# Pool-side scatter of token rows into the expert regions, with added SBUF scratch and filler work between the indirect DMAs

A Trainium2 kernel in raw Bass, reviewed for correctness before it was run.

## The reference

~~~python
import numpy as np
import jax
import jax.numpy as jnp
def _softmax(x, axis=-1):
    return jax.nn.softmax(x, axis=axis)
def _gelu(x):
    return jax.nn.gelu(x, approximate=True)
def _silu(x):
    return jax.nn.silu(x)
def _sigmoid(x):
    return jax.nn.sigmoid(x)
def _layernorm(x, axis=-1, eps=1e-05):
    m = jnp.mean(x, axis=axis, keepdims=True)
    v = jnp.var(x, axis=axis, keepdims=True)
    return (x - m) / jnp.sqrt(v + eps)
def _scatter_add(tgt, idx, src, axis=0):
    return tgt.at[idx].add(src)
def _segment_sum(src, seg, n):
    return jax.ops.segment_sum(src, seg, n)
kernel_name = 'mk_flamingo_gated_d1_seqx_r8_c4bdaf'
def setup_inputs(seed: int=0):
    np.random.seed(seed)
    _w = jnp.asarray
    def _rec_inputs():
        import jax
        import jax.numpy as jnp
        _rk = jax.random.key(seed)
        x = -0.0003929 + 0.9999 * jax.random.normal(jax.random.fold_in(_rk, 1), (64, 64, 128), jnp.float32)
        _lenS = 64 - jax.random.randint(jax.random.fold_in(_rk, 7), (64,), 0, max(1, 64 // 4) + 1, jnp.int32)
        _lenS2 = 64 - jax.random.randint(jax.random.fold_in(_rk, 8), (64,), 0, max(1, 64 // 4) + 1, jnp.int32)
        _ctx_1024P = jax.random.normal(jax.random.fold_in(_rk, 11), (64, 16, 128), jnp.float32)
        _ctx_1024c = jax.random.dirichlet(jax.random.fold_in(_rk, 511), 0.3 * jnp.ones((16,), jnp.float32), (64, 64))
        _ctx_1024t = jnp.einsum('bsk,bkd->bsd', _ctx_1024c, _ctx_1024P)
        _ctx_1024t = _ctx_1024t * jax.lax.rsqrt(jnp.mean(jnp.square(_ctx_1024t)) + 1e-12) * 0.953939
        ctx_1024 = 2.81802e-05 + 1.00001 * (_ctx_1024t + 0.3 * jax.random.normal(jax.random.fold_in(_rk, 611), (64, 64, 128), jnp.float32))
        _g = jax.random.normal(jax.random.fold_in(_rk, 9001), (2, 1), jnp.float32)
        _g = jnp.sign(_g) * jnp.maximum(jnp.abs(_g), 1.0) + (_g == 0) * 1.0
        g_xattn = _g[0]
        g_ffn = _g[1]
        return (x, ctx_1024, g_xattn, g_ffn)
    x, ctx_1024, g_xattn, g_ffn = _rec_inputs()
    def _L0_xattn_setup():
        import jax, jax.numpy as jnp
        import numpy as np
        B, L, D = (4, 512, 128)
        key = jax.random.key(seed)
        k1, k2 = jax.random.split(key)
        Q = jax.random.normal(k1, (B, L, D), dtype=jnp.float32)
        K = jax.random.normal(k2, (B, L, D), dtype=jnp.float32)
        return {'Q': Q, 'K': K}
    _L0_xattn_all = _L0_xattn_setup()
    _L0_xattn_in = {k: v for k, v in _L0_xattn_all.items() if k in ()}
    del _L0_xattn_all
    def _L0_ffn_setup():
        import jax, jax.numpy as jnp
        import numpy as np
        D_MODEL = 128
        N_EXPERTS = 8
        TOP_K = 2
        HIDDEN = 4 * D_MODEL
        key = jax.random.key(seed)
        ks = jax.random.split(key, 6)
        B, S = (2, 256)
        x = jax.random.normal(ks[0], (B, S, D_MODEL), dtype=jnp.float32)
        shared_w1 = jax.random.normal(ks[1], (HIDDEN, D_MODEL), dtype=jnp.float32) * 0.02
        shared_w2 = jax.random.normal(ks[2], (D_MODEL, HIDDEN), dtype=jnp.float32) * 0.02
        experts_w1 = jax.random.normal(ks[3], (N_EXPERTS, HIDDEN, D_MODEL), dtype=jnp.float32) * 0.02
        experts_w2 = jax.random.normal(ks[4], (N_EXPERTS, D_MODEL, HIDDEN), dtype=jnp.float32) * 0.02
        gate_w = jax.random.normal(ks[5], (N_EXPERTS, D_MODEL), dtype=jnp.float32) * 0.02
        return {'x': x, 'shared_w1': shared_w1, 'shared_w2': shared_w2, 'experts_w1': experts_w1, 'experts_w2': experts_w2, 'gate_w': gate_w}
    _L0_ffn_all = _L0_ffn_setup()
    _L0_ffn_in = {k: v for k, v in _L0_ffn_all.items() if k in ('shared_w1', 'shared_w2', 'experts_w1', 'experts_w2', 'gate_w')}
    del _L0_ffn_all
    return {'x': x, 'ctx_1024': ctx_1024, 'g_xattn': g_xattn, 'g_ffn': g_ffn, 'L0_ffn_shared_w1': _L0_ffn_in['shared_w1'], 'L0_ffn_shared_w2': _L0_ffn_in['shared_w2'], 'L0_ffn_experts_w1': _L0_ffn_in['experts_w1'], 'L0_ffn_experts_w2': _L0_ffn_in['experts_w2'], 'L0_ffn_gate_w': _L0_ffn_in['gate_w']}
def reference(x, ctx_1024, g_xattn, g_ffn, L0_ffn_shared_w1, L0_ffn_shared_w2, L0_ffn_experts_w1, L0_ffn_experts_w2, L0_ffn_gate_w):
    import jax
    import jax.numpy as jnp
    def _L0_xattn_ref(Q, K):
        import jax, jax.numpy as jnp
        import numpy as np
        B, L, D = (4, 512, 128)
        scores = jnp.einsum('btd,bsd->bts', K, K)
        Lq = Q.shape[1]
        mask = jnp.tril(jnp.ones((Lq, Lq), dtype=scores.dtype))
        scores = scores * mask[None, :, :]
        Q_proj = jnp.einsum('bts,bsd->btd', scores, Q)
        return Q + Q_proj
    def _L0_ffn_ref(x, shared_w1, shared_w2, experts_w1, experts_w2, gate_w):
        import jax, jax.numpy as jnp
        import numpy as np
        D_MODEL = 128
        N_EXPERTS = 8
        TOP_K = 2
        HIDDEN = 4 * D_MODEL
        B, S, D = x.shape
        T = B * S
        x_flat = x.reshape(T, D)
        shared = jnp.einsum('td,dh->th', x_flat, shared_w1.T)
        shared = jnp.einsum('th,hd->td', jax.nn.silu(shared), shared_w2.T)
        gate_logits = x_flat @ gate_w.T
        top_k_gates, top_k_idx = jax.lax.top_k(gate_logits, TOP_K)
        top_k_gates = jax.nn.softmax(top_k_gates, axis=1)
        gates = jnp.zeros((T, N_EXPERTS), dtype=x.dtype)
        gates = gates.at[jnp.arange(T)[:, None], top_k_idx].set(top_k_gates)
        h = jnp.einsum('td,ehd->teh', x_flat, experts_w1)
        expert_out = jnp.einsum('teh,edh->ted', jax.nn.silu(h), experts_w2)
        selected = jnp.einsum('ted,te->td', expert_out, gates)
        return (shared + selected).reshape(B, S, D)
    x = x + jnp.tanh(g_xattn[0]) * _L0_xattn_ref(_layernorm(x, axis=-1), ctx_1024)
    x = x + jnp.tanh(g_ffn[0]) * _L0_ffn_ref(_layernorm(x, axis=-1), L0_ffn_shared_w1, L0_ffn_shared_w2, L0_ffn_experts_w1, L0_ffn_experts_w2, L0_ffn_gate_w)
    return x
_drawn_inputs = setup_inputs
def setup_inputs(seed=0):
    import zlib
    import numpy as np
    out = dict(_drawn_inputs(seed))
    spreads = {}
    factors = {'L0_ffn_shared_w1': 24.876,
     'L0_ffn_shared_w2': 21.879,
     'L0_ffn_experts_w1': 32.011,
     'L0_ffn_experts_w2': 28.559,
     'L0_ffn_gate_w': 32.069}
    for name, (base, spread) in spreads.items():
        noise = np.random.default_rng([zlib.crc32(name.encode()), seed]).standard_normal(out[name].shape)
        drawn = base * np.exp(spread * noise) if base else spread * noise
        out[name] = jnp.asarray(drawn.astype(out[name].dtype))
    for name, factor in factors.items():
        out[name] = (out[name] * factor).astype(out[name].dtype)
    return out
~~~

## The kernel before

This version passed the check below.

Parts that the change does not touch are left out, as marked.

~~~python
import concourse.bass as bass
from concourse import mybir
from contextlib import ExitStack
def flamingo_gated_moe(nc, xP, ctxT, g_both, sw1T, sw2T, w1T, w2T, gateT, outP):
    f32 = mybir.dt.float32
    bf16 = mybir.dt.bfloat16
    i32 = mybir.dt.int32
    u32 = mybir.dt.uint32
    ALU = mybir.AluOpType
    ACT = mybir.ActivationFunctionType
    AX = mybir.AxisListType.X
    ds = bass.ds
    P = 128
    S = 64
    D = 128
    T = xP.shape[1]
    H = sw1T.shape[1]
    E = gateT.shape[1]
    K = 2
    TILES = T // P
    HC = H // P
    G = 4
    GROUPS = TILES // G
    GW = G * D
    EPS = 1e-5
    CHOICES = K * TILES
    USED = (K * T + E * (P - 1)) // P
    P_SHIFT = P.bit_length() - 1
    SPARE = USED - K * T // P
    PADS = E + SPARE
    REGION = T + P
    ROW = D + 4
    ID, LATER = D, D + 1
    X_RING = 12
    W_RING = 6
    Y_RING = 8
    UP_SLOTS = 4
    UP_AHEAD = 2
    SET = 4
    SETS = -(-USED // SET)
    T_AHEAD = 5
    UNITS = 2 * HC
    PER_STEP = 7
    LOADS = ((0, 1), (1, 2), (2, 4), (4, 6), (6, 8))
    load_of = [next(i for i, (a, b) in enumerate(LOADS) if a <= g < b) for g in range(GROUPS)]
    stack = ExitStack()
    with stack:
        def sb(name, shape, dt=f32):
            return stack.enter_context(nc.sbuf_tensor(name, shape, dt))
        def sem(name):
            return stack.enter_context(nc.semaphore(name))
        x_dram = nc.dram_tensor("expert_rows", ((E + 1) * REGION, ROW), f32, kind="Internal").ap()
        y_dram = nc.dram_tensor("y_rows", (K * T + PADS * P, D), f32, kind="Internal").ap()
        y_by_token = y_dram[0:K * T, :].rearrange("(p c) d -> p (c d)", p=P)
        xres = sb("xres", [P, T])
        kT = sb("kT", [D, T])
        nT = sb("nT", [D, T])
        n = sb("n", [P, TILES, ROW])
        pad = sb("pad", [P, PADS, ROW])
        sw1 = sb("sw1", [D, H])
        sw2 = sb("sw2", [P, HC * D])
        w2 = sb("w2", [P, E * HC * D])
        w1_ring = sb("w1_ring", [D, W_RING, H])
        gT = sb("gT", [D, E])
        ident = sb("ident", [P, P])
        mask = sb("mask", [P, P])
        ident4 = sb("ident4", [P, G, P], bf16)
        before = sb("before", [P, P], bf16)
        ones = sb("ones", [P, P], bf16)
        expert_row = sb("expert_row", [P, E])
        region_row = sb("region_row", [P, E])
        block_start = sb("block_start", [P, USED])
        tanh_g = sb("tanh_g", [P, 2])
        stats = sb("stats", [P, 2, 2, G, 6])
        mv = sb("mv", [P, GROUPS + 3, 2, G, 2])
        var_eps = sb("var_eps", [P, GROUPS + 3, 2, G])
        rstd = sb("rstd", [P, GROUPS + 3, 2, G])
        shift = sb("shift", [P, GROUPS + 3, 2, G])
        neg_mean = sb("neg_mean", [P, GROUPS + 3, 2, G])
        half_bits = sb("half_bits", [P, 2, G], i32)
        square = sb("square", [P, 2, G])
        minus_half = sb("minus_half", [P, G])
        warm = sb("warm", [P, 512], bf16)
        unused = sb("unused", [P, 2])
        q = sb("q", [P, 2, GW])
        scores = sb("scores", [P, 2, GW])
        sT = sb("sT", [P, 2, HC, GW])
        logit = sb("logit", [P, 2, G, E])
        top = sb("top", [P, TILES, 8])
        top_at = sb("top_at", [P, 2, G, 8], u32)
        expert = sb("expert", [P, TILES, K])
        pick = sb("pick", [P, 2, G, K, E])
        counted = sb("counted", [P, 2, E, G + 1], bf16)
        restart = sb("restart", [P, E, G + 1], bf16)
        so_far = sb("so_far", [P, 2, E, G + 1], bf16)
        where = sb("where", [P, E, G])
        placed = sb("placed", [P, G, K, E])
        slot = sb("slot", [P, TILES, K], i32)
        count_i = sb("count_i", [P, E], i32)
        count = sb("count", [P, E])
        padded = sb("padded", [P, E])
        upto_e = sb("upto_e", [P, E])
        ones_e = sb("ones_e", [P, E])
        gain_e = sb("gain_e", [P, E])
        end_row = sb("end_row", [1, E], i32)
        passed = sb("passed", [P, USED, E])
        gained = sb("gained", [1, USED, E])
        expert_of = sb("expert_of", [P, USED])
        row_f = sb("row_f", [1, USED])
        row_at = sb("row_at", [1, USED], i32)
        weight_at = sb("weight_at", [1, USED], i32)
        gate_e = sb("gate_e", [P, TILES])
        gate_d = sb("gate_d", [P, TILES])
        gate = sb("gate", [P, K, TILES])
        swapped = sb("swapped", [P, TILES])
        part = sb("part", [P, K, TILES])
        gates = sb("gates", [P, K, TILES])
        dest = sb("dest", [P, USED], i32)
        x_ring = sb("x_ring", [P, X_RING, ROW])
        xT = sb("xT", [D, 3, SET * P])
        hT = sb("hT", [P, UP_SLOTS, H])
        y = sb("y", [P, Y_RING, D])
        y_in = [(kT if g < GROUPS // 2 else nT)[:, g % (GROUPS // 2) * K * GW:(g % (GROUPS // 2) + 1) * K * GW]
                .rearrange("p (t k d) -> p t k d", k=K, d=D) for g in range(GROUPS)]
        bank = [stack.enter_context(nc.psum_tensor(f"bank{i}", [P, 512], f32)) for i in range(8)]
        ps_s, ps_q, ps_n = bank[0], bank[1], bank[2]
        ps_logit, ps_pos = bank[3][:, 0:G * E], bank[3][:, G * E:2 * G * E]
        ps_so, ps_sup = [bank[4], bank[7]], [bank[5], bank[6]]
        ps_x, ps_y = [bank[3], bank[1]], [bank[6], bank[7]]
        ps_up = [bank[4], bank[5], bank[0], bank[2]]
        shared = kT
        consts_ready = sem("consts_ready")
        pool_steps = sem("pool_steps")
        g_in = sem("g_in")
        gT_in = sem("gT_in")
        x_in = [sem(f"x_in{i}") for i in range(len(LOADS))]
        ctx_in = [sem(f"ctx_in{i}") for i in range(len(LOADS))]
        sw_in = sem("sw_in")
        w2_in = sem("w2_in")
        tanh_done = sem("tanh_done")
        s_psum = sem("s_psum")
        scores_done = sem("scores_done")
        warm_ready = sem("warm_ready")
        stats1_part = sem("stats1_part")
        stats1_done = sem("stats1_done")
        shift1_done = sem("shift1_done")
        q_done = sem("q_done")
        attn_psum = sem("attn_psum")
        x1_done = sem("x1_done")
        stats2_part = sem("stats2_part")
        stats2_done = sem("stats2_done")
        rstd2_done = sem("rstd2_done")
        shift2_done = sem("shift2_done")
        newton = sem("newton")
        n_done = sem("n_done")
        nT_psum = sem("nT_psum")
        nT_done = sem("nT_done")
        logit_psum = sem("logit_psum")
        logit_read = sem("logit_read")
        route = sem("route")
        top_done = sem("top_done")
        top_at_done = sem("top_at_done")
        so_far_done = sem("so_far_done")
        pos_psum = sem("pos_psum")
        pos_read = sem("pos_read")
        slots_done = sem("slots_done")
        x_scattered = sem("x_scattered")
        count_psum = sem("count_psum")
        end_row_done = sem("end_row_done")
        tables_done = sem("tables_done")
        padded_out = sem("padded_out")
        gap_done = sem("gap_done")
        gate_exp = sem("gate_exp")
        gates_done = sem("gates_done")
        sup_psum = sem("sup_psum")
        sT_done = sem("sT_done")
        sdown_done = sem("sdown_done")
        shared_out = sem("shared_out")
        shared_done = sem("shared_done")
        x_loaded = [sem(f"x_loaded{j}") for j in range(X_RING)]
        scattered = [sem(f"scattered{j}") for j in range(Y_RING)]
        w1_in = [sem(f"w1_in{j}") for j in range(W_RING)]
        xT_psum = sem("xT_psum")
        xT_done = sem("xT_done")
        dest_done = sem("dest_done")
        up_psum = sem("up_psum")
        hT_done = sem("hT_done")
        y_psum = sem("y_psum")
        y_done = sem("y_done")
        y_loaded = [sem(f"y_loaded{g}") for g in range(GROUPS)]
        scaled_done = sem("scaled_done")
        half_done = sem("half_done")
        out_done = sem("out_done")
        stored = sem("stored")
        def at_least(eng, semaphore, value):
            if value > 0:
                eng.wait_ge(semaphore, value)
        def blocks_of(s):
            return range(s * SET, min(USED, (s + 1) * SET))
        def group(g):
            return slice(g * GW, (g + 1) * GW)
        def tile(g, t):
            return slice(g * GW + t * D, g * GW + (t + 1) * D)
        def in_range(g):
            return 0 <= g < GROUPS
        def first(g):
            return g, 1
        def second(g):
            return g + 2, 0
        def units_of(step):
            return range((step - 1) * PER_STEP, min(UNITS * (GROUPS + 1), step * PER_STEP)) if step < GROUPS \
                else range((GROUPS - 1) * PER_STEP, UNITS * (GROUPS + 1))
        block = stack.enter_context(nc.Block())
        @block.sync
        def _(sp):
            for i, (a, b) in enumerate(LOADS):
                sp.dma_start(xres[:, a * GW:b * GW], xP[:, a * GW:b * GW]).then_inc(x_in[i], 16)
                if i == 2:
                    sp.dma_start(sw1[:, :], sw1T).then_inc(sw_in, 16)
                    sp.dma_start(sw2[:, :], sw2T).then_inc(sw_in, 16)
            for half in range(2):
                cols = slice(half * E * H // 2, (half + 1) * E * H // 2)
                sp.dma_start(w2[:, cols], w2T[:, cols]).then_inc(w2_in, 16)
            sp.wait_ge(consts_ready, 3)
            sp.dma_start(x_dram[E * REGION:E * REGION + SPARE * P, :].rearrange("(i p) d -> p i d", p=P), pad[:, E:, :]).then_inc(padded_out, 16)
            end_reg = [sp.alloc_register(f"sp_end{i}") for i in range(2)]
            sp.wait_ge(end_row_done, 1)
            for e in range(E):
                sp.reg_load(end_reg[e % 2], end_row[0:1, e:e + 1])
                at = sp.snap(end_reg[e % 2], min_val=e * REGION, max_val=e * REGION + T)
                sp.dma_start(x_dram[ds(at, P), :], pad[:, e, :]).then_inc(padded_out, 16)
            sp.wait_ge(tables_done, 1)
            weight_reg = [sp.alloc_register(f"sp_weight{i}") for i in range(2)]
            row_reg = [sp.alloc_register(f"sp_row{i}") for i in range(2)]
            def load_w1(b):
                slot_w = b % W_RING
                sp.reg_load(weight_reg[b % 2], weight_at[0:1, b:b + 1])
                at = sp.snap(weight_reg[b % 2], min_val=0, max_val=(E - 1) * H)
                at_least(sp, up_psum, b - W_RING + 1)
                sp.dma_start(w1_ring[:, slot_w], w1T[:, ds(at, H)]).then_inc(w1_in[slot_w], 16)
            def load_x(b):
                j = b % X_RING
                sp.reg_load(row_reg[b % 2], row_at[0:1, b:b + 1])
                at = sp.snap(row_reg[b % 2], min_val=0, max_val=E * REGION + (SPARE - 1) * P)
                at_least(sp, xT_psum, (b - X_RING) // SET + 1)
                at_least(sp, dest_done, b - X_RING + 1)
                sp.dma_start(x_ring[:, j], x_dram[ds(at, P), :]).then_inc(x_loaded[j], 16)
            for b in range(W_RING):
                load_w1(b)
            sp.wait_ge(padded_out, 16 * (E + 1))
            sp.wait_ge(x_scattered, 16 * CHOICES)
            for b in range(X_RING):
                load_x(b)
            for b in range(USED):
                if b + W_RING < USED:
                    load_w1(b + W_RING)
                if b + X_RING < USED:
                    load_x(b + X_RING)
            sp.wait_ge(shared_done, GROUPS)
            for j in range(Y_RING):
                sp.wait_ge(scattered[j], 16 * len(range(j, USED, Y_RING)))
            for g in range(GROUPS):
                sp.dma_start(y_in[g].rearrange("p t k d -> p (t k d)"), y_by_token[:, g * K * GW:(g + 1) * K * GW])\
                    .then_inc(y_loaded[g], 16)
            for g in range(GROUPS):
                sp.wait_ge(out_done, g + 1)
                sp.dma_start(outP[:, group(g)], xres[:, group(g)]).then_inc(stored, 16)
            sp.wait_ge(stored, 16 * GROUPS)
        @block.gpsimd
        def _(pool):
            step = [0]
            def chained(instruction):
                step[0] += 1
                instruction.then_inc(pool_steps, 1)
                pool.wait_ge(pool_steps, step[0])
            chained(pool.memset(minus_half[:, :], -0.5))
            chained(pool.memset(ident[:, :], 0.0))
            chained(pool.affine_select(out=ident[:, :], in_=ident[:, :], compare_op=ALU.not_equal, fill=1.0,
                                       base=0, pattern=[[-1, P]], channel_multiplier=1))
            chained(pool.memset(ident4[:, :, :], 0.0))
            chained(pool.affine_select(out=ident4[:, :, :], in_=ident4[:, :, :], compare_op=ALU.not_equal, fill=1.0,
                                       base=0, pattern=[[0, G], [-1, P]], channel_multiplier=1))
            chained(pool.memset(mask[:, :], 1.0))
            chained(pool.affine_select(out=mask[:, :], in_=mask[:, :], compare_op=ALU.is_ge, fill=0.0,
                                       base=0, pattern=[[1, P]], channel_multiplier=-1))
            chained(pool.affine_select(out=mask[:, S:P], in_=mask[:, S:P], compare_op=ALU.is_ge, fill=0.0,
                                       base=-S, pattern=[[0, P - S]], channel_multiplier=1))
            pool.memset(unused[:, 0:1], 0.0).then_inc(consts_ready, 1)
            def norm(slot_kind, done):
                slot, kind = slot_kind
                chained(pool.tensor_tensor(rstd[:, slot, kind], var_eps[:, slot, kind], minus_half[:, :], ALU.pow))
                pool.tensor_tensor(shift[:, slot, kind], neg_mean[:, slot, kind], rstd[:, slot, kind], ALU.mult).then_inc(done, 1)
            def norm1(g):
                pool.wait_ge(stats1_done, g + 1)
                norm(first(g), shift1_done)
            def norm2(g):
                pool.wait_ge(stats2_done, g + 1)
                norm(second(g), shift2_done)
            def routing_constants():
                chained(pool.memset(before[:, :], 1.0))
                chained(pool.affine_select(out=before[:, :], in_=before[:, :], compare_op=ALU.is_gt, fill=0.0,
                                           base=0, pattern=[[1, P]], channel_multiplier=-1))
                chained(pool.memset(ones[:, :], 1.0))
                chained(pool.memset(ones_e[:, :], 1.0))
                chained(pool.memset(n[:, :, D:ROW], 0.0))
                chained(pool.iota(n[:, :, ID], pattern=[[K, TILES]], base=0, channel_multiplier=CHOICES,
                                  allow_small_or_imprecise_dtypes=True))
                chained(pool.iota(expert_row[:, :], pattern=[[1, E]], base=0, channel_multiplier=0,
                                  allow_small_or_imprecise_dtypes=True))
                chained(pool.iota(region_row[:, :], pattern=[[REGION, E]], base=0, channel_multiplier=0,
                                  allow_small_or_imprecise_dtypes=True))
                pool.memset(unused[:, 1:2], 0.0).then_inc(consts_ready, 1)
            def block_constants():
                chained(pool.iota(block_start[:, :], pattern=[[P, USED]], base=0, channel_multiplier=0,
                                  allow_small_or_imprecise_dtypes=True))
                chained(pool.memset(pad[:, :, :], 0.0))
                chained(pool.memset(pad[:, :, LATER:LATER + 1], -1.0))
                chained(pool.iota(pad[:, :, ID], pattern=[[P, PADS]], base=K * T, channel_multiplier=1,
                                  allow_small_or_imprecise_dtypes=True))
                pool.memset(unused[:, 0:1], 0.0).then_inc(consts_ready, 1)
            def scatter_x(g, some):
                for t in some:
                    for k in range(K):
                        i = g * G + t
                        pool.indirect_dma_start(out=x_dram[:, :],
                                                out_offset=bass.IndirectOffsetOnAxis(ap=slot[:, i, k:k + 1], axis=0),
                                                in_=n[:, i, :], in_offset=None).then_inc(x_scattered, 16)
            norm1(0)
            norm1(1)
            routing_constants()
            norm1(2)
            norm2(0)
            norm1(3)
            norm2(1)
            block_constants()
            for g in range(GROUPS):
                pool.wait_ge(slots_done, g + 1)
                scatter_x(g, range(G))
            def scatter_y(b):
                j = b % Y_RING
                pool.wait_ge(dest_done, b + 1)
                pool.wait_ge(y_done, b + 1)
                pool.indirect_dma_start(out=y_dram[:, :],
                                        out_offset=bass.IndirectOffsetOnAxis(ap=dest[:, b:b + 1], axis=0),
                                        in_=y[:, j], in_offset=None).then_inc(scattered[j], 16)
            for b in range(USED):
                scatter_y(b)
        @block.scalar
        def _(act):
            act.dma_start(kT[:, 0:GW], ctxT[:, 0:GW]).then_inc(ctx_in[0], 16)
            act.dma_start(tanh_g[:, :], g_both).then_inc(g_in, 16)
            act.dma_start(gT[:, :], gateT).then_inc(gT_in, 16)
            for i in range(1, len(LOADS)):
                a, b = LOADS[i][0] * GW, LOADS[i][1] * GW
                act.dma_start(kT[:, a:b], ctxT[:, a:b]).then_inc(ctx_in[i], 16)
            act.preload_act_table(ACT.Silu)
            def centre_and_scale(g):
                slot, kind = first(g)
                if g < GROUPS // 2:
                    act.wait_ge(shift1_done, g + 1)
                else:
                    act.wait_ge(newton, g - 3)
                at_least(act, attn_psum, g - 1)
                for t in range(G):
                    act.activation(q[:, g % 2, t * D:(t + 1) * D], xres[:, tile(g, t)], ACT.Identity,
                                   bias=shift[:, slot, kind, t:t + 1], scale=rstd[:, slot, kind, t:t + 1]).then_inc(q_done, 1)
            def normalise(g):
                slot, kind = second(g)
                if g < 2:
                    act.wait_ge(shift2_done, g + 1)
                else:
                    act.wait_ge(newton, g - 1)
                for t in range(G):
                    act.activation(n[:, g * G + t, 0:D], xres[:, tile(g, t)], ACT.Identity,
                                   bias=shift[:, slot, kind, t:t + 1], scale=rstd[:, slot, kind, t:t + 1]).then_inc(n_done, 1)
            def evacuate_nT(g):
                act.wait_ge(nT_psum, g + 1)
                act.activation(nT[:, group(g)], ps_n[:, :], ACT.Copy).then_inc(nT_done, 1)
            def after_units(some):
                for u in some:
                    g, j = divmod(u, UNITS)
                    if j % 2 == 0 and in_range(g):
                        i = HC * g + j // 2
                        act.wait_ge(sup_psum, i + 1)
                        at_least(act, sdown_done, g - 1)
                        act.activation(sT[:, g % 2, j // 2], ps_sup[i % 2][:, :], ACT.Silu).then_inc(sT_done, 1)
                    if j == UNITS - 1 and in_range(g - 1):
                        act.wait_ge(sdown_done, g)
                        act.activation(shared[:, group(g - 1)], ps_so[(g - 1) % 2][:, :], ACT.Copy, scale=tanh_g[:, 1:2])\
                            .then_inc(shared_out, 1)
            centre_and_scale(0)
            act.wait_ge(g_in, 16)
            act.activation(tanh_g[:, :], tanh_g[:, :], ACT.Tanh).then_inc(tanh_done, 1)
            act.wait_ge(tanh_done, 1)
            centre_and_scale(1)
            normalise(0)
            for s in range(GROUPS):
                evacuate_nT(s)
                if in_range(s + 2):
                    centre_and_scale(s + 2)
                some = units_of(s) if s > 0 else range(0)
                after_units(some[:PER_STEP - 2])
                if in_range(s + 1):
                    normalise(s + 1)
                after_units(some[PER_STEP - 2:])
            after_units(units_of(GROUPS))
            act.wait_ge(gap_done, 1)
            act.activation(gate_e[:, :], gate_d[:, :], ACT.Exp).then_inc(gate_exp, 1)
            act.preload_act_table(ACT.Silu)
            def silu(b):
                act.wait_ge(up_psum, b + 1)
                at_least(act, y_psum, b - UP_SLOTS + 1)
                act.activation(hT[:, b % UP_SLOTS], ps_up[b % UP_SLOTS][:, :], ACT.Silu).then_inc(hT_done, 1)
            def evacuate_y(b):
                act.wait_ge(y_psum, b + 1)
                at_least(act, scattered[b % Y_RING], 16 * (b // Y_RING))
                act.activation(y[:, b % Y_RING], ps_y[b % 2][:, 0:D], ACT.Copy).then_inc(y_done, 1)
            for b in range(UP_AHEAD):
                silu(b)
            for b in range(USED):
                if b + UP_AHEAD < USED:
                    silu(b + UP_AHEAD)
                evacuate_y(b)
            act.wait_ge(gates_done, 1)
            for g in range(GROUPS):
                act.wait_ge(y_loaded[g], 16)
                for t in range(G):
                    act.activation(y_in[g][:, t, 1], y_in[g][:, t, 1], ACT.Copy,
                                   scale=gates[:, 1, g * G + t:g * G + t + 1]).then_inc(scaled_done, 1)
        @block.vector
        def _(dve):
            step = [0]
            def chained(instruction):
                step[0] += 1
                instruction.then_inc(route, 1)
                dve.wait_ge(route, step[0])
            def mean_variance(g, slot_kind, which, part_done):
                slot, kind = slot_kind
                for t in range(G):
                    dve.bn_stats(stats[:, which, g % 2, t, :], xres[:, tile(g, t)]).then_inc(part_done, 1)
                dve.wait_ge(part_done, G * (2 * g + 1))
                for t in range(G):
                    dve.bn_aggr(mv[:, slot, kind, t, :], stats[:, which, g % 2, t, :]).then_inc(part_done, 1)
                dve.wait_ge(part_done, G * (2 * g + 2))
            def for_power(slot_kind):
                slot, kind = slot_kind
                dve.tensor_scalar(neg_mean[:, slot, kind], mv[:, slot, kind, :, 0], -1.0, None, ALU.mult)
                return dve.tensor_scalar(var_eps[:, slot, kind], mv[:, slot, kind, :, 1], EPS, None, ALU.add)
            def statistics1(g):
                dve.wait_ge(x_in[load_of[g]], 16)
                mean_variance(g, first(g), 0, stats1_part)
            def norms(slot, kinds):
                out, var = rstd[:, slot, kinds], var_eps[:, slot, kinds]
                bits, sq = half_bits[:, kinds], square[:, kinds]
                chained(dve.tensor_scalar(var, mv[:, slot, kinds, :, 1], EPS, None, ALU.add))
                chained(dve.tensor_scalar(bits, var.bitcast(i32), 1, None, ALU.logical_shift_right))
                chained(dve.tensor_scalar(out.bitcast(i32), bits, -1.0, float(0x5f3759df), ALU.mult, ALU.add))
                for _ in range(3):
                    chained(dve.tensor_tensor(sq, out, out, ALU.mult))
                    chained(dve.scalar_tensor_tensor(out=sq, in0=sq, scalar=-0.5, in1=var, op0=ALU.mult, op1=ALU.mult))
                    chained(dve.scalar_tensor_tensor(out=out, in0=sq, scalar=1.5, in1=out, op0=ALU.add, op1=ALU.mult))
                return dve.scalar_tensor_tensor(out=shift[:, slot, kinds], in0=mv[:, slot, kinds, :, 0], scalar=-1.0,
                                                in1=out, op0=ALU.mult, op1=ALU.mult)
            def mask_scores(g):
                if g == 0:
                    dve.wait_ge(consts_ready, 1)
                at_least(dve, attn_psum, g - 1)
                dve.wait_ge(s_psum, g + 1)
                dve.tensor_tensor(scores[:, g % 2].rearrange("p (t d) -> p t d", d=P),
                                  ps_s[:, :].rearrange("p (t d) -> p t d", d=P),
                                  mask[:, :].unsqueeze(1).to_broadcast([P, G, P]), ALU.mult).then_inc(scores_done, 1)
            def residual(g):
                if g == 0:
                    dve.wait_ge(tanh_done, 1)
                dve.wait_ge(attn_psum, g + 1)
                dve.scalar_tensor_tensor(out=xres[:, group(g)], in0=ps_q[:, :], scalar=tanh_g[:, 0:1],
                                         in1=xres[:, group(g)], op0=ALU.mult, op1=ALU.add).then_inc(x1_done, 1)
                dve.wait_ge(x1_done, g + 1)
                mean_variance(g, second(g), 1, stats2_part)
            def add_shared(g):
                dve.wait_ge(shared_out, g + 1)
                dve.tensor_tensor(xres[:, group(g)], xres[:, group(g)], shared[:, group(g)], ALU.add).then_inc(shared_done, 1)
            def choose(g):
                j = g % 2
                tiles = slice(g * G, (g + 1) * G)
                if g == 0:
                    dve.wait_ge(consts_ready, 2)
                dve.wait_ge(logit_psum, g + 1)
                dve.tensor_copy(logit[:, j], ps_logit.rearrange("p (t e) -> p t e", e=E)).then_inc(logit_read, 1)
                dve.wait_ge(logit_read, g + 1)
                for t in range(G):
                    dve.max(out=top[:, g * G + t, :], in_=logit[:, j, t, :]).then_inc(top_done, 1)
                dve.wait_ge(top_done, G * (g + 1))
                for t in range(G):
                    dve.max_index(out=top_at[:, j, t, :], in_max=top[:, g * G + t, :], in_values=logit[:, j, t, :])\
                        .then_inc(top_at_done, 1)
                dve.wait_ge(top_at_done, G * (g + 1))
                chained(dve.tensor_copy(expert[:, tiles, :], top_at[:, j, :, 0:K]))
                chained(dve.tensor_tensor(pick[:, j],
                                          expert[:, tiles, :].unsqueeze(3).to_broadcast([P, G, K, E]),
                                          expert_row[:, :].unsqueeze(1).unsqueeze(1).to_broadcast([P, G, K, E]),
                                          ALU.is_equal))
                chained(dve.tensor_tensor(counted[:, j, :, 1:].rearrange("p e t -> p t e"), pick[:, j, :, 0], pick[:, j, :, 1],
                                          ALU.add))
                dve.tensor_tensor_scan(so_far[:, j].rearrange("p e t -> p (e t)"),
                                       restart[:, :, :].rearrange("p e t -> p (e t)"),
                                       counted[:, j].rearrange("p e t -> p (e t)"), 0.0, ALU.mult, ALU.add)\
                    .then_inc(so_far_done, 1)
                dve.wait_ge(so_far_done, g + 1)
                chained(dve.tensor_copy(counted[:, 1 - j, :, 0:1], so_far[:, j, :, G:G + 1]))
                chained(dve.tensor_tensor(n[:, tiles, LATER], expert[:, tiles, 0], expert[:, tiles, 1], ALU.max))
            def place(g):
                tiles = slice(g * G, (g + 1) * G)
                dve.wait_ge(pos_psum, g + 1)
                dve.tensor_tensor(where[:, :, :], ps_pos.rearrange("p (e t) -> p e t", t=G),
                                  region_row[:, :].unsqueeze(2).to_broadcast([P, E, G]), ALU.add).then_inc(pos_read, 1)
                dve.wait_ge(pos_read, g + 1)
                chained(dve.tensor_tensor(placed[:, :, :, :], pick[:, g % 2],
                                          where[:, :, :].rearrange("p e t -> p t e").unsqueeze(2)
                                          .to_broadcast([P, G, K, E]), ALU.mult))
                dve.tensor_reduce(slot[:, tiles, :], placed[:, :, :, :], AX, ALU.max).then_inc(slots_done, 1)
            def tables():
                dve.wait_ge(consts_ready, 3)
                dve.wait_ge(count_psum, 1)
                chained(dve.tensor_copy(count[:, :], ps_pos[:, 0:E]))
                dve.tensor_tensor(end_row[:, :], count[0:1, :], region_row[0:1, :], ALU.add).then_inc(end_row_done, 1)
                chained(dve.tensor_scalar(count_i[:, :], count[:, :], float(P - 1), None, ALU.add))
                chained(dve.tensor_scalar(count_i[:, :], count_i[:, :], P_SHIFT, P_SHIFT, ALU.logical_shift_right,
# ... lines 529 to 756 left out
def kernel(**inputs):
# ... lines 758 to 760 left out
    P = 128
    x = np.asarray(inputs["x"])
    B, S, D = x.shape
    T = B * S
    w1, w2 = np.asarray(inputs["L0_ffn_experts_w1"]), np.asarray(inputs["L0_ffn_experts_w2"])
    sw1, sw2 = np.asarray(inputs["L0_ffn_shared_w1"]), np.asarray(inputs["L0_ffn_shared_w2"])
    E, H, _ = w1.shape
# ... lines 768 to 779 left out
    for name, a in laid_out.items():
        a = np.ascontiguousarray(a)
        arrays[f"in_{name}"] = a
        args.append(nc.dram_tensor(f"in_{name}", a.shape, mybir.dt.from_np(a.dtype), kind="ExternalInput").ap())
    out = nc.dram_tensor("out", (P, T), mybir.dt.float32, kind="ExternalOutput").ap()
# ... lines 785 to 788 left out
~~~

## The change

The change spaces out the 64 indirect DMAs that the Pool queue issues when it scatters normalised token rows into `expert_rows`. A new SBUF scratch tensor, `spacer`, is filled with zeros after each scatter, so that the engine does a fixed amount of other work before it starts the next one. Nothing reads the scratch. The routing, the tables and the expert pipeline are meant to stay as they were.

~~~diff
--- before.py
+++ after.py
@@ -80,8 +80,9 @@
         half_bits = sb("half_bits", [P, 2, G], i32)
         square = sb("square", [P, 2, G])
         minus_half = sb("minus_half", [P, G])
         warm = sb("warm", [P, 512], bf16)
+        spacer = sb("spacer", [P, 400])
         unused = sb("unused", [P, 2])
         q = sb("q", [P, 2, GW])
         scores = sb("scores", [P, 2, GW])
         sT = sb("sT", [P, 2, HC, GW])
@@ -324,8 +325,9 @@
                         i = g * G + t
                         pool.indirect_dma_start(out=x_dram[:, :],
                                                 out_offset=bass.IndirectOffsetOnAxis(ap=slot[:, i, k:k + 1], axis=0),
                                                 in_=n[:, i, :], in_offset=None).then_inc(x_scattered, 16)
+                        pool.memset(spacer[:, :], 0.0)
             norm1(0)
             norm1(1)
             routing_constants()
             norm1(2)
~~~

## The check

The check is the build for the chip, then a run in the instruction-level simulator with its race detector on. The run must end, and the outputs must be finite and agree with the reference within bounds. The ways it can end:

A. it passes
B. a data race: two accesses to the same memory (SBUF, PSUM or DRAM) that nothing orders, a PSUM bank conflict among them
C. a semaphore race: a wait that different increments can meet, or an increment or clear that is not ordered with a wait and can change what the wait sees
D. deadlock or hang: instructions wait on each other for ever, whether the build finds the cycle, the simulator stops, or the run times out
E. NaN or inf turns up in an output or on the way
F. wrong values: finite, but they differ from the reference by more than the check allows
G. a read of memory that was never written or still holds another tile's data, or an access out of bounds
H. the build refuses the kernel: no space, an operand or instruction that the hardware rules do not allow, or a check of the builder such as low-precision accumulation
I. the chip stops the program with an error

## The review, before the run

**What changed.** There is one new tensor, `spacer = sb("spacer", [P, 400])`, and one new Pool instruction, `pool.memset(spacer[:, :], 0.0)`. The memset runs once per `(t, k)` in `scatter_x`: 8 groups × 4 tiles × 2 choices = 64 times. It carries no `then_inc`, and no wait is added.

**Repeated writes to `spacer` (least trusted).** Consecutive memsets write the same 1600 bytes per partition.
- Within a group, eight memsets are separated only by indirect DMA issues. No `chained` or `wait_ge` stands between them.
- Elsewhere on Pool, overlapping writes go through `chained`, for example `memset(pad…)` before the `LATER` column and the `iota`. A detector that demands a completed semaphore for every same-engine write-after-write would object here.
- The hazard itself is closed by program order. The Trainium skill's GPSIMD Engine Reference says core k owns its own 16 partitions and leaves stale data only where a Pool instruction reads what a different core wrote. Here the same core writes the same partitions in FIFO order, and nothing reads them.
- The passing code already leans on in-order completion. In `for_power`, `neg_mean` is written with no semaphore of its own. The `var_eps` instruction returned after it is evidently the one that signals `stats1_done`, and Pool then reads `neg_mean`. This supports the view that the detector knows engine order, but does not settle write against write.

**`spacer` against other agents.** No DMA and no other engine names it. The scatter reads `n[:, i, :]` and `slot[:, i, k:k + 1]` and writes `x_dram`, so an asynchronous DMA cannot overlap the memset. Safe.

**Scatter inputs.** `pool.wait_ge(slots_done, g + 1)` still precedes each group's eight DMAs. Neither `slot` nor `n` is touched by the memset. Safe.

**Semaphore counts.**
- `x_scattered` still receives 64 × 16 = 1024, and SP waits for `16 * CHOICES` = 1024, the full total.
- The memset increments nothing, so `pool_steps`, `consts_ready`, `shift1_done` and `shift2_done` keep their values.
- No wait sees a new source of increments. Safe.

**Deadlock.** The memset waits on nothing, so Pool's wait graph is unchanged.
- Pool needs `slots_done` from DVE, then `dest_done` and `y_done`.
- SP needs `x_scattered` before its first `load_x`.
- Pool is only delayed: 400 elements near one element per cycle at 1.2 GHz is about 0.33 µs, or roughly 21 µs over 64 memsets, plus dispatch. That does not threaten a timeout.

**Delay exposing a latent race.** SP starts its gathers only after the full `x_scattered` and `padded_out` counts. Later reuse of `x_ring` and `y` is guarded by `xT_psum`, `dest_done` and `scattered[j]`. None of these orderings depends on how early Pool issues a scatter.

**SBUF space.**
- T = 4096, USED = (8192 + 1016) // 128 = 71 and PADS = 15.
- `xres`, `kT`, `nT`, `w2` and `sT` take 16384 bytes each, `n` takes 16896, `w1_ring` 12288, `hT` 8192, `pad` 7920, `x_ring` 6336 and `xT` 6144.
- With all the small tensors the total is about 175,000 bytes per partition, including the new 1600.
- The Trainium skill's SBUF page gives about 208 KiB usable, so it fits. The 1600 bytes also keep later tensors aligned.

**Operand legality.** It is an fp32 SBUF memset on Pool over 128 partitions, the same form as `minus_half` and `ones_e`. No PSUM operand is involved. Safe.

**Uninitialised reads and numerics.** `spacer` is never read, and no computed value changes. Scatter indices and row contents are as before.

**Remaining doubt.** The only open question is whether the detector reports unsynchronised write-after-write on one engine to a dead buffer. In-order Pool execution argues that it does not.

Chances: A 65, B 29, C 1, D 1, E 0.5, F 1, G 0.5, H 1.5, I 0.5.

Forecast: A

## The result

The version failed with a data race.

~~~text
RaceCondition: Single-core race (core 0)
WRITE(spacer) without proper synchronization with prior op WRITE(spacer) which is Pool instruction #42, but this WRITE is only synchronized with Pool instructions through #39.
Prior Instruction I-1419 :  PL Memset out=[dt.float32@spacer_set:[[400, 128], [1, 400]]] mode=Const constant=0 
Current Instruction I-1423 :  PL Memset out=[dt.float32@spacer_set:[[400, 128], [1, 400]]] mode=Const constant=0 
~~~

## The repair

A later version passed the same check. Against the failing version:

~~~diff
--- before.py
+++ after.py
@@ -320,19 +320,19 @@
                                   allow_small_or_imprecise_dtypes=True))
                 pool.memset(unused[:, 0:1], 0.0).then_inc(consts_ready, 1)
             def scatter_x(g, some):
                 for t in some:
                     for k in range(K):
                         i = g * G + t
                         pool.indirect_dma_start(out=x_dram[:, :],
                                                 out_offset=bass.IndirectOffsetOnAxis(ap=slot[:, i, k:k + 1], axis=0),
                                                 in_=n[:, i, :], in_offset=None).then_inc(x_scattered, 16)
-                        pool.memset(spacer[:, :], 0.0)
+                        chained(pool.memset(spacer[:, :], 0.0))
             norm1(0)
             norm1(1)
             routing_constants()
             norm1(2)
             norm2(0)
             norm1(3)
             norm2(1)
             block_constants()
             for g in range(GROUPS):
~~~

## Why

**The fault.** `scatter_x` ends each `(t, k)` trip with `pool.memset(spacer[:, :], 0.0)`. All 64 trips write the same 400 fp32 columns. The memset has no `then_inc`, and no wait in the printed code covers its completion. The next trip writes the same bytes again. Between two such memsets in a group stands only `pool.indirect_dma_start(...).then_inc(x_scattered, 16)`. Its increment reports the transfer, and Pool does not wait for it there. The two writes therefore follow each other in program order alone, and the race detector does not accept that as ordering here.

**The numbers in the message.** Pool's last wait on its own progress before the scatters is in `block_constants`. It belongs to the chained `iota` that fills `pad[:, :, ID]`. Three Pool instructions follow:
- `pool.memset(unused[:, 0:1], 0.0).then_inc(consts_ready, 1)`, which Pool never waits for;
- the first scatter;
- the first `spacer` memset.

If the `iota` is #39 and the scatter takes one number, the first `spacer` memset is #42. The next write of `spacer` is the second trip's (g=0, t=0, k=1). That matches "which is Pool instruction #42" and "only synchronized with Pool instructions through #39".

This is a relative count. Counting the printed calls from the start of the Pool block gives 37 for the first `spacer` memset. Nothing shown says what the other five numbers are.

**Between groups.** `pool.wait_ge(slots_done, g + 1)` does not help. It is met by DVE's `tensor_reduce` into `slot`, and no `spacer` memset signals DVE. So none of the 63 successive pairs is ordered by a semaphore in the printed code. The detector reported one pair.

**The repair.** One line changes, to `chained(pool.memset(spacer[:, :], 0.0))`. `chained` adds `then_inc(pool_steps, 1)` and makes Pool wait for the new step count before it goes on. The printed Pool block has 26 chained steps before the scatters: 8 for the first constants, 6 in the norms, 8 in `routing_constants` and 4 in `block_constants`. The memsets become steps 27 to 90. Each has landed before Pool issues the next scatter, so every pair is really ordered. This cures the ordering the detector asked for and does not hide it. It also makes the spacing stricter, because Pool now waits out each memset.

The `spacer = sb("spacer", [P, 400])` allocation, the scatter's own operands and the `x_scattered` total of 1024 have nothing to do with the failure and stay as they were.

**Not settled.** The run stopped at the race, so the failing version's output values are not known. Whether separate column ranges for successive memsets would also have passed was not run.

## On a chip

Probably only the checker objects. The change adds no reader of `spacer` and every write puts the same zeros there, so either order leaves the same bytes. The Trainium skill's GPSIMD Engine Reference also has each core serve its own 16 partitions, and it puts the stale-data hazard on reads of what a different core wrote; no chip run is shown.

## The review in hindsight

The review named the failing place as "least trusted", described the exact objection, and gave B 29. It then dismissed it: "The hazard itself is closed by program order." That answers whether a chip would be harmed. The check asks whether a semaphore orders the two writes.

The supporting step was weak: "The passing code already leans on in-order completion." In the `for_power` case, as the review reads it, a later instruction on the same engine signals and the reader waits for that signal, which then covers the earlier write. No Pool wait covers any `spacer` memset. The review conceded that the example "does not settle write against write", and still forecast A.

The evidence was already quoted in the review. `block_constants` writes `pad` by a chained `memset` and then overwrites a column by another chained `memset`, both on Pool. The passing code thus put a wait between two overlapping writes of one engine. The review noted this habit and explained it away. Asking, for the second `spacer` memset, which wait proves that the first has finished would have found none in the code.

The counts, the SBUF budget and the deadlock reasoning were not contradicted by the run shown.

## What to carry to other kernels

When raw code with hand-placed semaphores gains filler or scratch writes inside a loop, treat the scratch as a real buffer: this race detector refused two Pool writes of the same bytes with no wait between them, although one engine made both and nothing reads them. For each repeated write by an engine other than TensorE, name the wait or the explicit drain that proves the previous one finished. A semaphore on a later compute instruction of that engine can stand for an earlier write, but not before it has been waited for; do not take an increment on a DMA or a trailing nop for that. Harmlessness on the chip and acceptance by the detector are separate questions.
